# A change to a kernel

A Trainium2 kernel in Tile. Each change is traced through the code before it is run; then its result is given, and at the end why.

## The inputs

The reference program's inputs, by name, type and shape:

~~~text
L0_attn_a_x: float32 [16, 256, 128]
L0_attn_a_Wq: float32 [128, 128]
L0_attn_a_bq: float32 [128]
L0_attn_a_Wk: float32 [128, 128]
L0_attn_a_bk: float32 [128]
L0_attn_a_Wv: float32 [128, 128]
L0_attn_a_bv: float32 [128]
L0_attn_a_Wp: float32 [128, 128]
L0_attn_a_bp: float32 [128]
L0_attn_b_Wq: float32 [128, 128]
L0_attn_b_bq: float32 [128]
L0_attn_b_Wk: float32 [128, 128]
L0_attn_b_bk: float32 [128]
L0_attn_b_Wv: float32 [128, 128]
L0_attn_b_bv: float32 [128]
L0_attn_b_Wo: float32 [128, 128]
L0_attn_b_bo: float32 [128]
L0_attn_b_rel_emb: float32 [257, 8]
L0_ffn_gate_weight: float32 [8, 128]
L0_ffn_w1: float32 [8, 512, 128]
L0_ffn_b1: float32 [8, 512]
L0_ffn_w2: float32 [8, 128, 512]
L0_ffn_b2: float32 [8, 128]
~~~

## The kernel

This version passes the check below. Parts that the changes do not touch are left out, as marked.

~~~python
from contextlib import ExitStack
import numpy as np
import concourse.bass as bass
import concourse.tile as tile
from concourse import mybir
from concourse._compat import with_exitstack
F32 = mybir.dt.float32
I32 = mybir.dt.int32
AF = mybir.ActivationFunctionType
ALU = mybir.AluOpType
AX = mybir.AxisListType
PSUM = bass.MemoryType.PSUM
DRAM = bass.MemoryType.DRAM
P = 128
NB, T, C = 16, 256, 128
NH, DH = 16, 8
NG, NJ = 4, 4
NTILE = NB * T // P
NE, HID = 8, 512
NHC = HID // P
TOPK = 4 * 128 * 6
NLOG = NB * T * NE
NEED = float(NLOG - TOPK + 1)
CH = 512
NCHUNK = NB * T // CH
EARLY = 2 * NE
SCALE = DH**-0.5
EPS = 1e-5
MAXREL = 128
QB = 8
NQB = T // QB
NU = NQB // 4
STRIP = T + (NQB - 1) * QB
CONSTS = {}
def _consts():
    p = np.arange(P)
    parts = {
        "ident": np.eye(P),
        "mask": p[:, None] // DH % DH == np.arange(DH)[None, :],
    }
    at = 0
    for name, a in parts.items():
        CONSTS[name] = (at, at + a.shape[1])
        at += a.shape[1]
    return np.concatenate([a.astype(np.float32) for a in parts.values()], axis=1)
_CONSTS = _consts()
VECS = {
    "a_bq": NG, "a_bk": NG, "a_bv": 1, "b_bq": 1, "b_bk": 1, "b_bv": 1,
    "gw": NE, "b1": NE * NHC, "b2": NE,
}
HEAD = _CONSTS.shape[1] + sum(VECS.values())
@with_exitstack
def hybrid_kernel(ctx: ExitStack, tc: tile.TileContext, io):
    nc = tc.nc
    cpool = ctx.enter_context(tc.tile_pool(name="cpool", bufs=1))
    small = ctx.enter_context(tc.tile_pool(name="small", bufs=4))
    dpool = ctx.enter_context(tc.tile_pool(name="dpool", bufs=2, space=DRAM))
    def load(name, shape, queue, src=None):
        t = cpool.tile(shape, F32, tag=name, name=name)
        queue.dma_start(t, io[name] if src is None else src)
        return t
    xr = io["x"].rearrange("(b t p) c -> b p t c", b=NB, p=P)
    outr = io["out"].rearrange("(b t p) c -> b p t c", b=NB, p=P)
    xs = [load("x0", [P, T // P, C], nc.sync, xr[0])]
    head = load("head", [P, HEAD], nc.scalar)
    a_w = load("a_w", [P, 4, C], nc.sync)
    for b in range(1, NB):
        xs.append(load(f"x{b}", [P, T // P, C], nc.sync, xr[b]))
    a_bp = load("a_bp", [P, C], nc.scalar, io["a_bp"].partition_broadcast(P))
    b_bo = load("b_bo", [P, C], nc.scalar, io["b_bo"].partition_broadcast(P))
    b_w = load("b_w", [P, 4, C], nc.sync)
    w1 = load("w1", [P, NE * HID], nc.sync)
    w2 = load("w2", [P, NE * NHC, C], nc.sync)
    wa = {n: a_w[:, i, :] for i, n in enumerate("qkvp")}
    wb = {n: b_w[:, i, :] for i, n in enumerate("qkvo")}
    def const(name):
        lo, hi = CONSTS[name]
        return head[:, lo:hi]
    at, vecs = _CONSTS.shape[1], {}
    for n, width in VECS.items():
        vecs[n] = head[:, at : at + width]
        at += width
    a_bq, a_bk, a_bv, b_bq, b_bk, b_bv, gw, b1, b2 = (vecs[n] for n in VECS)
    ident = const("ident")
    power = cpool.tile([P, T // P], F32, tag="power", name="power")
    nc.gpsimd.memset(power, -0.5)
    ones = cpool.tile([P, P], F32, tag="ones", name="ones")
    xn2 = [cpool.tile([P, CH], F32, tag=f"xn2_{i}", name=f"xn2_{i}") for i in range(NCHUNK)]
    logits = cpool.tile([P, NTILE, NE], F32, tag="logits", name="logits")
    def evac(dst, src, on_act):
        if on_act:
            nc.scalar.copy(dst, src)
        else:
            nc.vector.tensor_copy(dst, src)
    def normalise(b):
        n = T // P
        stats = small.tile([P, n, 6], F32, tag="stats", name=f"stats{b}")
        mv = small.tile([P, n, 2], F32, tag="mv", name=f"mv{b}")
# ... lines 99 to 101 left out
        ve = small.tile([P, n], F32, tag="ve", name=f"ve{b}")
        rstd = small.tile([P, n], F32, tag="rstd", name=f"rstd{b}")
        nc.gpsimd.tensor_scalar(ve, mv[:, :, 1], EPS, None, ALU.add)
        nc.gpsimd.tensor_tensor(rstd, ve, power, ALU.pow)
        xn = small.tile([P, n, C], F32, tag="xn", name=f"xn{b}")
# ... lines 107 to 112 left out
    def layernorm(b, dst, psum, mb=1):
        xn = normalise(b)
        yield
        yield from channels(xn, dst, psum, mb)
    def channels(xn, dst, psum, mb):
        pt = psum.tile([P, T], F32, tag="m", name="lnT", bufs=mb)
        for t in range(T // P):
            nc.tensor.transpose(pt[:, t * P : (t + 1) * P], xn[:, t, :], ident)
        nc.vector.tensor_copy(dst, pt)
        yield
    def gate_logits(b, psum, mb=1):
        half = b % 2
        dst = xn2[b // 2][:, half * T : (half + 1) * T]
        yield from layernorm(b, dst, psum, mb)
        pl = psum.tile([P, T // P, NE], F32, tag="m", name=f"pl{b}", bufs=mb)
        for t in range(T // P):
            nc.tensor.matmul(
                pl[:, t, :], dst[:, t * P : (t + 1) * P], gw, start=True, stop=True
            )
        nc.vector.tensor_copy(logits[:, b * 2 : b * 2 + 2, :], pl)
        yield
    def attention_a(place, filling):
        with ExitStack() as st:
            wpool = st.enter_context(tc.tile_pool(name="a_w", bufs=1))
            pool = st.enter_context(tc.tile_pool(name="a_2", bufs=2))
            work = st.enter_context(tc.tile_pool(name="a_3", bufs=3))
            psum = st.enter_context(tc.tile_pool(name="a_ps", bufs=1, space=PSUM))
            wT = {}
            for n in "qk":
                wT[n] = wpool.tile([P, NG, NJ, 32], F32, tag=f"w{n}", name=f"w{n}")
                nc.gpsimd.memset(wT[n], 0.0)
            nms = []
            for i in range(4):
                nm = wpool.tile([P, 2, NJ, 32], F32, tag=f"nm{i}", name=f"a_nm{i}")
# ... lines 147 to 149 left out
            for i in range(3):
                va = wpool.tile([P, 2, NH, 32], F32, tag=f"va{i}", name=f"a_va{i}")
# ... lines 152 to 156 left out
            for n in "qkvp":
                w = wa[n]
                alpha = small.tile([P, 1], F32, tag="alpha", name=f"alpha_{n}")
# ... lines 160 to 163 left out
                s = pool.tile([P, C], F32, tag="sgn", name=f"sgn_{n}")
# ... lines 165 to 169 left out
                pt = psum.tile([P, C], F32, tag="m", name=f"wT_{n}", bufs=2)
                nc.tensor.transpose(pt, s, ident)
                if n in "vp":
                    wT[n] = wpool.tile([P, C], F32, tag=f"w{n}", name=f"w{n}")
# ... lines 174 to 180 left out
            bq = wpool.tile([P, NG], F32, tag="bqs", name="bqs")
            nc.vector.tensor_scalar(bq, a_bq, SCALE, None, ALU.mult)
            q, k, va, xnT, qaug, probs, heads, ys, yTs = ({} for _ in range(9))
            def half_bank(name):
                return psum.tile([P, T], F32, tag="m", name=name, bufs=2)
            def channels(b, pt):
                for t in range(2):
                    nc.tensor.transpose(pt[:, t * P : (t + 1) * P], xns[b][:, t, :], ident)
                yield
                xnT[b] = pool.tile([P, T], F32, tag="xnT", name=f"a_xnT{b}")
                nc.vector.tensor_copy(xnT[b], pt)
            def project(b, n, half):
                dst, bias = (q, bq) if n == "q" else (k, a_bk)
                if not half:
                    dst[b] = work.tile([P, NG, T], F32, tag=f"{n}s", name=f"a_{n}s{b}")
                pp = psum.tile([P, 2, T], F32, tag="m", name=f"a_p{n}{b}_{half}", bufs=2)
# ... lines 197 to 208 left out
            def project_v(b):
                pv = psum.tile([P, 2, C], F32, tag="m", name=f"a_pv{b}", bufs=2)
                for t in range(2):
                    nc.tensor.matmul(
                        pv[:, t, :], xnT[b][:, t * P : (t + 1) * P], wT["v"],
                        start=True, stop=True,
                    )
                yield
                va[b] = vas[b % 3]
                nc.scalar.copy(
                    va[b][:, :, :, 0:DH], pv.rearrange("p t (h d) -> p t h d", d=DH)
                )
            def scores(G, j):
                b, g = divmod(G, NG)
                rows = slice(32 * j, 32 * j + 32)
                sc = psum.tile([P, 2, T], F32, tag="s", name=f"a_s{G}_{j}", bufs=3)
                for t in range(2):
                    nc.tensor.matmul(
                        sc[:, t, :], q[b][rows, g, t * P : (t + 1) * P], k[b][rows, g, :],
                        start=True, stop=True,
                    )
                    yield
                nc.vector.tensor_reduce(
                    nms[G % 4][:, :, j, 0:1].rearrange("p t o -> p (t o)"),
                    sc, AX.X, ALU.max, negate=True,
                )
            def maxima(G, pm):
                b, g = divmod(G, NG)
                for t in range(2):
                    nc.tensor.transpose(
                        pm[:, t * P : (t + 1) * P],
                        nms[G % 4][:, t].rearrange("p j e -> p (j e)"), ident,
                    )
                yield
                qaug[G] = work.tile([P, T], F32, tag="qa", name=f"a_qa{G}")
                nc.vector.tensor_tensor(qaug[G], q[b][:, g, :], pm, ALU.add)
            def exponentials(G, j):
                b, g = divmod(G, NG)
                rows = slice(32 * j, 32 * j + 32)
                sc = psum.tile([P, 2, T], F32, tag="t", name=f"a_t{G}_{j}", bufs=3)
# ... lines 249 to 254 left out
                pT = work.tile([P, 2, T], F32, tag="pT", name=f"a_pT{G}_{j}", bufs=14)
                nc.scalar.activation(pT, sc, AF.Exp)
                probs[G, j] = pT
            def values(b, half):
                po = psum.tile([P, 2, T], F32, tag="m", name=f"a_o{b}_{half}", bufs=2)
                for i in range(2):
                    g = 2 * half + i
                    for t in range(2):
                        for j in range(NJ):
                            nc.tensor.matmul(
                                po[32 * j : 32 * j + 32, i, :], va[b][:, t, NJ * g + j, :],
                                probs[b * NG + g, j][:, t, :], start=t == 0, stop=t == 1,
                            )
                if not half:
                    heads[b] = work.tile([P, NG, T], F32, tag="oT", name=f"a_oT{b}")
                nc.scalar.copy(heads[b][:, 2 * half : 2 * half + 2, :], po)
            def tokens(b, t):
                if not t:
                    ys[b] = work.tile([P, 2, NH, DH], F32, tag="y", name=f"a_y{b}")
                po = psum.tile([P, NH, 32], F32, tag="m", name=f"a_oq{b}_{t}", bufs=2)
                for g in range(NG):
                    nc.tensor.transpose(
                        po[:, NJ * g : NJ * g + NJ, :].rearrange("p h e -> p (h e)"),
                        heads[b][:, g, t * P : (t + 1) * P], ident,
                    )
                yield
                rs = small.tile([P, NH], F32, tag="rs", name=f"a_rs{b}_{t}")
                nc.vector.reciprocal(rs, po[:, :, DH])
                nc.vector.tensor_tensor(
                    ys[b][:, t], po[:, :, 0:DH],
                    rs.unsqueeze(2).to_broadcast([P, NH, DH]), ALU.mult,
                )
            def turn_back(b, py):
                for t in range(2):
                    nc.tensor.transpose(
                        py[:, t * P : (t + 1) * P],
                        ys[b][:, t].rearrange("p h d -> p (h d)"), ident,
                    )
                yield
                yTs[b] = work.tile([P, T], F32, tag="yT", name=f"a_yT{b}")
                nc.vector.tensor_scalar(yTs[b], py, a_bv, None, ALU.add)
                nc.gpsimd.tensor_tensor(
                    xs[b], xs[b], a_bp.unsqueeze(1).to_broadcast([P, 2, C]), ALU.add
                )
            def project_out(b, pp):
                for t in range(2):
                    nc.tensor.matmul(
                        pp[:, t * P : (t + 1) * P], yTs[b][:, t * P : (t + 1) * P],
                        wT["p"], start=True, stop=True,
                    )
                yield
                nc.vector.tensor_tensor(
                    xs[b], xs[b], pp.rearrange("p (t c) -> p t c", c=C), ALU.add
                )
                xns[b] = normalise(b)
            def gate_channels(b, pt):
                dst = xn2[b // 2][:, b % 2 * T : (b % 2 + 1) * T]
                for t in range(2):
                    nc.tensor.transpose(pt[:, t * P : (t + 1) * P], xns[b][:, t, :], ident)
                yield
                nc.vector.tensor_copy(dst, pt)
            def gate(b, pl):
                pl = pl[:, 0 : 2 * NE].rearrange("p (t e) -> p t e", e=NE)
                for t in range(2):
                    at = b % 2 * T + t * P
                    nc.tensor.matmul(
                        pl[:, t, :], xn2[b // 2][:, at : at + P], gw, start=True, stop=True
                    )
                yield
                nc.vector.tensor_copy(logits[:, b * 2 : b * 2 + 2, :], pl)
            def together(*parts):
                parts = list(parts)
                while parts:
                    parts = [g for g in parts if next(g, parts) is None]
            def of(b):
                return 0 <= b < NB
# ... lines 331 to 338 left out
            for i in range(NG * (NB + 3)):
                b = i // NG
                for half in range(2):
# ... lines 342 to 352 left out
                    if i >= n + 2 and len(own) < 20:
                        own.append(next(filling))
                    if slot == 1 and of(b - 1):
                        values(b - 1, 0)
                    if slot == 5 and of(b - 1):
                        values(b - 1, 1)
                    if not half:
                        bank = psum.tile([P, 2, T], F32, tag="m", name=f"a_m{i}", bufs=2)
                        parts = []
                        if 1 <= i < n + 1:
                            parts.append(maxima(i - 1, bank[:, 0]))
                        piece, of_batch = (
                            (gate_channels, b - 3), (turn_back, b - 2), (project_out, b - 2),
                            (gate, b - 3),
                        )[slot // 2]
                        if of(of_batch):
                            parts.append(piece(of_batch, bank[:, 1]))
                        together(*parts)
                    if of(b + 1):
# ... lines 372 to 378 left out
                        if slot == 6:
                            together(project_v(b + 1))
                    if slot == 5 and of(b + 2):
                        xns[b + 2] = normalise(b + 2)
                    if slot == 7 and of(b - 1):
                        for t in range(2):
                            together(tokens(b - 1, t))
    def attention_b(outer):
        wpool = outer.enter_context(tc.tile_pool(name="b_w", bufs=1))
        pools = [outer.enter_context(tc.tile_pool(name="b_1", bufs=1))]
        half = T - 1
        ext = wpool.tile([DH, 2 * T - 1], F32, tag="ext", name="ext")
        lo = half - MAXREL
        mid = 2 * MAXREL + 1
        nc.sync.dma_start(ext[:, lo : lo + mid], io["relT"])
        nc.vector.tensor_copy(ext[:, 0:lo], ext[:, lo : lo + 1].to_broadcast([DH, lo]))
        nc.vector.tensor_copy(
            ext[:, lo + mid :],
            ext[:, lo + mid - 1 : lo + mid].to_broadcast([DH, 2 * T - 1 - lo - mid]),
        )
        strip = wpool.tile([P, STRIP], F32, tag="strip", name="strip")
        for i in range(P // DH):
            at = QB - 1 - i % QB
            nc.sync.dma_start(strip[DH * i : DH * (i + 1), :], ext[:, at : at + STRIP])
        vas = []
        for i in range(2):
            va = wpool.tile([P, 2, NH, 32], F32, tag=f"va{i}", name=f"b_va{i}")
            nc.gpsimd.memset(va, 0.0)
            nc.gpsimd.memset(va[:, :, :, DH : DH + 1], 1.0)
            vas.append(va)
        mask = const("mask")
        batch, probs, turned, heads, ys = {}, {}, {}, {}, {}
        def prologue(b):
            xnT = wpool.tile([P, T], F32, tag="xnT", name=f"b_xnT{b}", bufs=2)
            xn = normalise(b)
            yield
            yield from channels(xn, xnT, *banks[-1])
            pool = pools[b % 2]
            pq = banks[-1][0].tile([P, 2, T], F32, tag="m", name=f"b_pqk{b}", bufs=banks[-1][1])
            for i, n in enumerate("qk"):
                nc.tensor.matmul(pq[:, i, :], wb[n], xnT, start=True, stop=True)
            qT = pool.tile([P, QB, NQB], F32, tag="qT", name=f"b_qT{b}")
            qv = qT.rearrange("p q n -> p n q")
            nc.vector.tensor_scalar(
                qv, pq[:, 0, :].rearrange("p (n q) -> p n q", q=QB),
                b_bq, SCALE, ALU.add, ALU.mult,
            )
            kT = pool.tile([P, T], F32, tag="kT", name=f"b_kT{b}")
            nc.scalar.activation(kT, pq[:, 1, :], AF.Identity, bias=b_bk, scale=1.0)
            qs = dpool.tile([P, QB, NQB], F32, tag="qs", name=f"b_qs{b}")
            nc.sync.dma_start(qs, qT)
            z = pool.tile([P, DH, NQB], F32, tag="z", name=f"b_z{b}")
            for r in range(2):
                for q in range(QB):
                    at = 64 * r + DH * q
                    nc.sync.dma_start(
                        z[at : at + DH],
                        qs[64 * r : 64 * r + 64, q].rearrange("(h d) n -> d h n", d=DH),
                    )
            qd = pool.tile([P, NQB, DH, QB], F32, tag="qd", name=f"b_qd{b}")
            qb_ = pool.tile([P, NQB, DH, QB], F32, tag="qb", name=f"b_qb{b}")
            nh = NQB // 2
            full = [P, nh, DH, QB]
            for n in range(0, NQB, nh):
                nc.gpsimd.tensor_tensor(
                    qd[:, n : n + nh],
                    qv[:, n : n + nh].unsqueeze(2).to_broadcast(full),
                    mask.unsqueeze(1).unsqueeze(3).to_broadcast(full),
                    ALU.mult,
                )
            zv = z.rearrange("p h n -> p n h")
            for n in range(0, NQB, nh):
                nc.gpsimd.tensor_tensor(
                    qb_[:, n : n + nh],
                    zv[:, n : n + nh].unsqueeze(3).to_broadcast(full),
                    mask.unsqueeze(1).unsqueeze(1).to_broadcast(full),
                    ALU.mult,
                )
            va = vas[b % 2]
            batch[b] = (qd, qb_, kT, va)
            yield
            pv = banks[-1][0].tile([P, 2, C], F32, tag="m", name=f"b_pv{b}", bufs=banks[-1][1])
            for t in range(2):
                nc.tensor.matmul(
                    pv[:, t, :], xnT[:, t * P : (t + 1) * P], wb["v"],
                    start=True, stop=True,
                )
            nc.scalar.copy(
                va[:, :, :, 0:DH], pv.rearrange("p t (h d) -> p t h d", d=DH)
            )
            yield
        started = []
        def begin(psum):
            def pieces():
                first, second = prologue(0), prologue(1)
                next(first)
                yield
                next(first)
                next(second)
                yield
                next(first)
                yield
                next(first)
                next(second)
                started.append(second)
                yield
            if not begun:
                banks.append((psum, 2))
                begun.append(pieces())
            return begun[0]
        begun, banks = [], []
        def run(place, filling):
            with ExitStack() as st:
                main(st, place, filling)
        def main(st, place, filling):
            pools.append(st.enter_context(tc.tile_pool(name="b_2", bufs=1)))
            pool = st.enter_context(tc.tile_pool(name="b_4", bufs=2))
            work = st.enter_context(tc.tile_pool(name="b_3", bufs=3))
            psum = st.enter_context(tc.tile_pool(name="b_ps", bufs=1, space=PSUM))
            banks.append((psum, 4))
            def scores(U):
                b, i = divmod(U, NU)
                qd, qb_, kT, _ = batch[b]
                sc = [
                    psum.tile([P, 2, T], F32, tag="s", name=f"b_s{U}_{r}", bufs=4)
                    for r in range(2)
                ]
                for u in range(2):
                    for rel in range(2):
                        for r in range(2):
                            rows = slice(64 * r, 64 * r + 64)
                            for c in range(2):
                                n = 4 * i + 2 * u + c
                                u0 = STRIP - T - QB * n
                                nc.tensor.matmul(
                                    sc[r][64 * c : 64 * c + 64, u, :],
                                    (qb_ if rel else qd)[rows, n].rearrange(
                                        "p h q -> p (h q)"
                                    ),
                                    strip[rows, u0 : u0 + T] if rel else kT[rows, :],
                                    start=not rel, stop=bool(rel),
                                )
                probs[U] = []
                for r in range(2):
                    nm = small.tile([P, 2], F32, tag="nm", name=f"b_nm{U}_{r}", bufs=8)
                    nc.vector.tensor_reduce(nm, sc[r], AX.X, ALU.max, negate=True)
                    pr = work.tile([P, 2, T], F32, tag="pr", name=f"b_pr{U}_{r}", bufs=8)
                    for u in range(2):
                        nc.scalar.activation(
                            pr[:, u, :], sc[r][:, u, :], AF.Exp,
                            bias=nm[:, u : u + 1], scale=1.0,
                        )
                    probs[U].append(pr)
            def turn(U, r):
                half, i = divmod(U, NU // 2)
                if i == 0 and r == 0:
                    turned[half] = [
                        pool.tile(
                            [P, 2, NQB // 4, 2, DH, QB], F32, tag=f"pT{k}",
                            name=f"b_pT{half}_{k}",
                        )
                        for k in range(2)
                    ]
                pr = probs[U][r]
                pt = psum.tile([P, 2, 2, P], F32, tag="m", name=f"b_t{U}_{r}", bufs=4)
                for kt in range(2):
                    for u in range(2):
                        nc.tensor.transpose(
                            pt[:, kt, u], pr[:, u, kt * P : (kt + 1) * P], ident
                        )
                evac(
                    turned[half][r][:, :, 2 * i : 2 * i + 2].rearrange(
                        "p k u c h q -> p k u (c h q)"
                    ),
                    pt, on_act=i % 2 == 1,
                )
            def values(b, t):
                va = batch[b][3]
                po = psum.tile([P, NG, P], F32, tag="m", name=f"b_o{b}_{t}", bufs=4)
                for g in range(NG):
                    for kt in range(2):
                        for j in range(NJ):
                            r, h = divmod(NJ * g + j, DH)
                            nc.tensor.matmul(
                                po[32 * j : 32 * j + 32, g, :], va[:, kt, NJ * g + j, :],
                                turned[2 * b + t][r][:, kt, :, :, h].rearrange(
                                    "p u c q -> p (u c) q"
                                ),
                                start=kt == 0, stop=kt == 1,
                            )
                oT = work.tile([P, NG, P], F32, tag="oT", name=f"b_oT{b}_{t}", bufs=2)
                nc.scalar.copy(oT, po)
                heads[b, t] = oT
            def tokens(b, t):
                if t == 0:
                    ys[b] = work.tile([P, 2, NH, DH], F32, tag="y", name=f"b_y{b}", bufs=2)
                po = psum.tile([P, NH, 32], F32, tag="m", name=f"b_oq{b}_{t}", bufs=4)
                for g in range(NG):
                    nc.tensor.transpose(
                        po[:, NJ * g : NJ * g + NJ, :].rearrange("p h e -> p (h e)"),
                        heads[b, t][:, g, :], ident,
                    )
                rs = small.tile([P, NH], F32, tag="rs", name=f"b_rs{b}_{t}")
                nc.vector.reciprocal(rs, po[:, :, DH])
                nc.vector.tensor_tensor(
                    ys[b][:, t], po[:, :, 0:DH],
                    rs.unsqueeze(2).to_broadcast([P, NH, DH]), ALU.mult,
                )
            def epilogue(b):
                nc.gpsimd.tensor_tensor(
                    xs[b], xs[b], b_bo.unsqueeze(1).to_broadcast([P, 2, C]), ALU.add
                )
                py = psum.tile([P, T], F32, tag="m", name=f"b_py{b}", bufs=4)
                for t in range(2):
                    nc.tensor.transpose(
                        py[:, t * P : (t + 1) * P],
                        ys[b][:, t].rearrange("p h d -> p (h d)"), ident,
                    )
                yT = work.tile([P, T], F32, tag="yT", name=f"b_yT{b}", bufs=2)
                nc.vector.tensor_scalar(yT, py, b_bv, None, ALU.add)
                yield
                pp = psum.tile([P, 2, C], F32, tag="m", name=f"b_pp{b}", bufs=4)
                for t in range(2):
                    nc.tensor.matmul(
                        pp[:, t, :], yT[:, t * P : (t + 1) * P], wb["o"],
                        start=True, stop=True,
                    )
                nc.vector.tensor_tensor(xs[b], xs[b], pp, ALU.add)
                gate = gate_logits(b, psum, 4)
                next(gate)
                yield
                yield from gate
            st.enter_context(tc.manual_schedule(engines={mybir.EngineType.PE}))
            def advance(g):
                return g is not None and next(g, g) is None
            ahead = started
            per = NU // 2
            background, own = [], []
            for step in range(per * (NB + 2)):
                b, i = divmod(step, per)
                if step < per * NB:
                    for u in range(2):
                        scores(2 * step + u)
                turning = []
                if 1 <= step <= per * NB:
                    turning = [(2 * step - 2 + u, r) for u in range(2) for r in range(2)]
                for U, r in turning[:2]:
                    turn(U, r)
                background = [g for g in background if advance(g)]
                if ahead and i in (0, 1) and not advance(ahead[0]):
                    ahead.pop(0)
                if i == 1 and 0 <= b - 1 < NB:
                    tokens(b - 1, 1)
                    background.append(epilogue(b - 1))
                if i == 2 and b + 2 < NB:
                    ahead = [prologue(b + 2)]
                    advance(ahead[0])
                if i == 3:
                    if ahead:
                        advance(ahead[0])
                    if b < NB:
                        tokens(b, 0)
                for U, r in turning[2:]:
                    turn(U, r)
                if step >= per * NB:
                    place["h"] = (epool, 5, psum, "s", 4)
                    place["y"] = (psum, "s", 4)
                    place["raw"] = (epool, 4)
                    for _ in range(min(4, 20 - len(own))):
                        own.append(next(filling))
                if i == 0 and 0 <= b - 1 < NB:
                    values(b - 1, 1)
                if i == 2 and b < NB:
                    values(b, 0)
        return begin, run
    def h_unit(place, c, e, k):
        pool, bufs, psum, tag, mb = place["h"]
        ph = psum.tile([P, CH], F32, tag=tag, name=f"ph{c}_{e}_{k}", bufs=mb)
        m = e * NHC + k
        nc.tensor.matmul(ph, w1[:, m * P : (m + 1) * P], xn2[c], start=True, stop=True)
        hT = pool.tile([P, CH], F32, tag="hT", name=f"hT{c}_{e}_{k}", bufs=bufs)
        nc.scalar.activation(
            hT, ph, AF.Gelu_apprx_tanh, bias=b1[:, m : m + 1], scale=1.0
        )
        return hT
    def y_unit(place, c, e, hs):
        psum, tag, mb = place["y"]
        py = psum.tile([P, CH], F32, tag=tag, name=f"py{c}_{e}", bufs=mb)
        for k in range(NHC):
            nc.tensor.matmul(
                py, w2[:, e * NHC + k, :], hs[k], start=k == 0, stop=k == NHC - 1
            )
        return py
    def early(place, raw):
        prev = None
        for i in range(EARLY + 1):
            c, e = divmod(i, NE)
            hs = []
            for k in range(NHC):
                if i < EARLY:
                    hs.append(h_unit(place, c, e, k))
                    yield
                if k == 0 and prev is not None:
                    py = y_unit(place, *prev)
                    pool, bufs = place["raw"]
                    y = pool.tile([P, CH], F32, tag="raw", name=f"raw{i}", bufs=bufs)
                    nc.scalar.activation(
                        y, py, AF.Identity, bias=b2[:, prev[1] : prev[1] + 1], scale=1.0
                    )
                    raw.append(y)
                    yield
            prev = (c, e, hs)
    def experts(last, place, raw, filling, middle):
        with ExitStack() as st:
            hpool = st.enter_context(tc.tile_pool(name="f_h", bufs=1))
            pool = st.enter_context(tc.tile_pool(name="f_2", bufs=2))
            psum = st.enter_context(tc.tile_pool(name="f_ps", bufs=1, space=PSUM))
            lf = logits.rearrange("p t e -> p (t e)")
            kth = []
            def count(threshold, name):
                ge = small.tile([P, NTILE * NE], F32, tag="ge", name=f"ge{name}", bufs=2)
                cnt = small.tile([P, 1], F32, tag="cnt", name=f"cnt{name}")
                nc.vector.tensor_scalar(
                    ge, lf, threshold, 0.0, ALU.is_ge, ALU.add, accum_out=cnt
                )
                pc = psum.tile([P, 1], F32, tag="c", name=f"pc{name}")
                nc.tensor.matmul(pc, ones, cnt, start=True, stop=True)
                return pc
            def search():
                pc = count(0.0, "s")
                f = small.tile([P, 1], I32, tag="f", name="f_s")
                nc.vector.tensor_scalar(f, pc, NEED, -1.0, ALU.is_lt, ALU.mult)
                cand = small.tile([P, 1], I32, tag="cand", name="cand_s")
                nc.vector.tensor_scalar(cand, f, 1 << 30, None, ALU.bitwise_xor)
                yield
                for bit in range(30, -1, -1):
                    pc = count(cand.bitcast(F32), bit)
                    d = small.tile([P, 1], I32, tag="d", name=f"d{bit}")
# ... lines 717 to 719 left out
                    if bit:
                        nxt = small.tile([P, 1], I32, tag="cand", name=f"cand{bit}")
# ... lines 722 to 724 left out
                    new = small.tile([P, 1], I32, tag="f", name=f"f{bit}")
# ... lines 726 to 729 left out
            def broadcast_gates(c, e):
                gb = pool.tile([P, CH], F32, tag="gb", name=f"gb{c}_{e}", bufs=7)
                nc.sync.dma_start(
                    gb.rearrange("p (t k) -> p t k", k=P),
                    gd[c * 4 * NE : (c + 1) * 4 * NE, :]
                    .rearrange("(t e) k -> e t k", e=NE)[e]
                    .partition_broadcast(P),
                )
                return gb
            accs = {}
            def gated(c, e, y, bias):
                gb = broadcast_gates(c, e)
                if e == 0:
                    accs[c] = pool.tile([P, CH], F32, tag="acc", name=f"acc{c}", bufs=2)
                    dst = accs[c]
                else:
                    dst = pool.tile([P, CH], F32, tag="gy", name=f"gy{c}_{e}")
# ... lines 747 to 752 left out
            def residual(c):
                pr = psum.tile([P, 4, C], F32, tag="m", name=f"f_pr{c}", bufs=2)
                for t in range(4):
                    nc.tensor.transpose(pr[:, t, :], accs[c][:, t * P : (t + 1) * P], ident)
                for j in range(2):
                    b = 2 * c + j
                    nc.vector.tensor_tensor(
                        xs[b], xs[b], pr[:, 2 * j : 2 * j + 2, :], ALU.add
                    )
                    if last:
                        nc.sync.dma_start(outr[b], xs[b])
# ... lines 764 to 771 left out
            gates = pool.tile([P, NTILE * NE], F32, tag="gates", name="gates", bufs=1)
# ... lines 773 to 775 left out
            gd = dpool.tile([NTILE * NE, P], F32, tag="gd", name="gd")
            for j in range(2):
                pg = psum.tile([P, P], F32, tag="m", name=f"pg{j}", bufs=2)
                nc.tensor.transpose(pg, gates[:, j * P : (j + 1) * P], ident)
                gT = pool.tile([P, P], F32, tag="gT", name=f"gT{j}")
# ... lines 781 to 804 left out
    epool = ctx.enter_context(tc.tile_pool(name="epool", bufs=1))
    def fill():
        place, raw = {}, []
        return place, raw, early(place, raw)
    ahead = fill()
# ... lines 810 to 813 left out
        ahead = fill()
        run(*ahead[::2])
    experts(True, *ahead, None)
def _spread(v, extra):
    out = np.zeros((NJ, 32, NG), np.float32)
    out[:, 0] = extra
    out[:, 1 : 1 + DH] = v.reshape(NG, NJ, DH).transpose(1, 2, 0)
    return out.reshape(P, NG)
def kernel(**inputs):
# ... lines 823 to 850 left out
    for name, v in arrays.items():
        v = np.ascontiguousarray(v)
        sent[f"in_{name}"] = v
        io[name] = nc.dram_tensor(
            f"in_{name}", v.shape, mybir.dt.from_np(v.dtype), kind="ExternalInput"
        ).ap()
    io["out"] = nc.dram_tensor("out_x", (NB * T, C), F32, kind="ExternalOutput").ap()
# ... lines 858 to 862 left out
~~~

## The check

Each version is built for the chip and then run in the instruction-level simulator with its race detector on. The run must end, and the outputs must be finite and agree with the reference within bounds. A version can fail by a data race, a semaphore race, a deadlock, NaN or inf, wrong values, a read of memory that it has not written, or a refusal by the build. The simulator fills memory that was never written with NaN and refuses most reads of bytes that still belong to an earlier tile. Tile gives a tile its slot at its first write; tiles of one tag take their slots in the order in which the code first writes them, while other ready work may be reordered; a deadlock over slots is found when the kernel is built.

## Change 1, to the kernel above

~~~diff
--- before.py
+++ after.py
@@ -30,13 +30,15 @@
 QB = 8
 NQB = T // QB
 NU = NQB // 4
-STRIP = T + (NQB - 1) * QB
+RB = 4
+NRB = T // RB
+STRIP = T + (NRB - 1) * RB
 CONSTS = {}
 def _consts():
     p = np.arange(P)
     parts = {
         "ident": np.eye(P),
-        "mask": p[:, None] // DH % DH == np.arange(DH)[None, :],
+        "mask": p[:, None] // DH % NJ == np.arange(NJ)[None, :],
     }
     at = 0
     for name, a in parts.items():
@@ -398,7 +400,7 @@
         )
         strip = wpool.tile([P, STRIP], F32, tag="strip", name="strip")
         for i in range(P // DH):
-            at = QB - 1 - i % QB
+            at = RB - 1 - i % RB
             nc.sync.dma_start(strip[DH * i : DH * (i + 1), :], ext[:, at : at + STRIP])
         vas = []
         for i in range(2):
@@ -406,6 +408,11 @@
             nc.gpsimd.memset(va, 0.0)
             nc.gpsimd.memset(va[:, :, :, DH : DH + 1], 1.0)
             vas.append(va)
+        def spread_tile(pool, i):
+            t = pool.tile([P, NQB, 2, NJ, 2, RB], F32, tag="qb", name=f"b_qb{i}")
+            nc.gpsimd.memset(t, 0.0)
+            return t
+        qbs = [spread_tile(wpool, 0)]
         mask = const("mask")
         batch, probs, turned, heads, ys = {}, {}, {}, {}, {}
         def prologue(b):
@@ -417,40 +424,40 @@
             pq = banks[-1][0].tile([P, 2, T], F32, tag="m", name=f"b_pqk{b}", bufs=banks[-1][1])
             for i, n in enumerate("qk"):
                 nc.tensor.matmul(pq[:, i, :], wb[n], xnT, start=True, stop=True)
-            qT = pool.tile([P, QB, NQB], F32, tag="qT", name=f"b_qT{b}")
-            qv = qT.rearrange("p q n -> p n q")
+            qT = pool.tile([P, RB, NRB], F32, tag="qT", name=f"b_qT{b}")
             nc.vector.tensor_scalar(
-                qv, pq[:, 0, :].rearrange("p (n q) -> p n q", q=QB),
+                qT.rearrange("p q n -> p n q"),
+                pq[:, 0, :].rearrange("p (n q) -> p n q", q=RB),
                 b_bq, SCALE, ALU.add, ALU.mult,
             )
             kT = pool.tile([P, T], F32, tag="kT", name=f"b_kT{b}")
             nc.scalar.activation(kT, pq[:, 1, :], AF.Identity, bias=b_bk, scale=1.0)
-            qs = dpool.tile([P, QB, NQB], F32, tag="qs", name=f"b_qs{b}")
+            qs = dpool.tile([P, RB, NRB], F32, tag="qs", name=f"b_qs{b}")
             nc.sync.dma_start(qs, qT)
-            z = pool.tile([P, DH, NQB], F32, tag="z", name=f"b_z{b}")
-            for r in range(2):
-                for q in range(QB):
-                    at = 64 * r + DH * q
+            z = pool.tile([P, NJ, NRB], F32, tag="z", name=f"b_z{b}")
+            for r in range(4):
+                for q in range(RB):
+                    at = 32 * r + DH * q
                     nc.sync.dma_start(
                         z[at : at + DH],
-                        qs[64 * r : 64 * r + 64, q].rearrange("(h d) n -> d h n", d=DH),
-                    )
-            qd = pool.tile([P, NQB, DH, QB], F32, tag="qd", name=f"b_qd{b}")
-            qb_ = pool.tile([P, NQB, DH, QB], F32, tag="qb", name=f"b_qb{b}")
-            nh = NQB // 2
-            full = [P, nh, DH, QB]
-            for n in range(0, NQB, nh):
+                        qs[32 * r : 32 * r + 32, q].rearrange("(h d) n -> d h n", d=DH),
+                    )
+            qd = pool.tile([P, NQB, NJ, 2, RB], F32, tag="qd", name=f"b_qd{b}")
+            qb_ = qbs[b % 2]
+            full = [P, NQB, NJ, RB]
+            for f in range(2):
                 nc.gpsimd.tensor_tensor(
-                    qd[:, n : n + nh],
-                    qv[:, n : n + nh].unsqueeze(2).to_broadcast(full),
+                    qd[:, :, :, f],
+                    qT[:, :, f : NRB : 2].rearrange("p q n -> p n q").unsqueeze(2)
+                    .to_broadcast(full),
                     mask.unsqueeze(1).unsqueeze(3).to_broadcast(full),
                     ALU.mult,
                 )
-            zv = z.rearrange("p h n -> p n h")
-            for n in range(0, NQB, nh):
+            for f in range(2):
                 nc.gpsimd.tensor_tensor(
-                    qb_[:, n : n + nh],
-                    zv[:, n : n + nh].unsqueeze(3).to_broadcast(full),
+                    qb_[:, :, f, :, f],
+                    z[:, :, f : NRB : 2].rearrange("p h n -> p n h").unsqueeze(3)
+                    .to_broadcast(full),
                     mask.unsqueeze(1).unsqueeze(1).to_broadcast(full),
                     ALU.mult,
                 )
@@ -479,7 +486,6 @@
                 next(first)
                 yield
                 next(first)
-                next(second)
                 started.append(second)
                 yield
             if not begun:
@@ -495,84 +501,93 @@
             pool = st.enter_context(tc.tile_pool(name="b_4", bufs=2))
             work = st.enter_context(tc.tile_pool(name="b_3", bufs=3))
             psum = st.enter_context(tc.tile_pool(name="b_ps", bufs=1, space=PSUM))
-            banks.append((psum, 4))
+            banks.append((psum, 3))
+            qbs.append(spread_tile(pools[1], 1))
             def scores(U):
-                b, i = divmod(U, NU)
-                qd, qb_, kT, _ = batch[b]
-                sc = [
-                    psum.tile([P, 2, T], F32, tag="s", name=f"b_s{U}_{r}", bufs=4)
-                    for r in range(2)
-                ]
-                for u in range(2):
-                    for rel in range(2):
-                        for r in range(2):
-                            rows = slice(64 * r, 64 * r + 64)
-                            for c in range(2):
-                                n = 4 * i + 2 * u + c
-                                u0 = STRIP - T - QB * n
-                                nc.tensor.matmul(
-                                    sc[r][64 * c : 64 * c + 64, u, :],
-                                    (qb_ if rel else qd)[rows, n].rearrange(
-                                        "p h q -> p (h q)"
-                                    ),
-                                    strip[rows, u0 : u0 + T] if rel else kT[rows, :],
-                                    start=not rel, stop=bool(rel),
-                                )
-                probs[U] = []
-                for r in range(2):
-                    nm = small.tile([P, 2], F32, tag="nm", name=f"b_nm{U}_{r}", bufs=8)
-                    nc.vector.tensor_reduce(nm, sc[r], AX.X, ALU.max, negate=True)
-                    pr = work.tile([P, 2, T], F32, tag="pr", name=f"b_pr{U}_{r}", bufs=8)
-                    for u in range(2):
+                lanes = []
+                if U < total:
+                    sc[U] = [
+                        psum.tile([P, 2, T], F32, tag="s", name=f"b_s{U}_{k}", bufs=5)
+                        for k in range(2)
+                    ]
+                    lanes += [(U, 0), (U, 1)]
+                if U:
+                    lanes += [(U - 1, 2), (U - 1, 3)]
+                for step in range(3):
+                    for c in range(4):
+                        for unit, r in lanes:
+                            b, i = divmod(unit, NU)
+                            qd, qb_, kT, _ = batch[b]
+                            rows, n = slice(32 * r, 32 * r + 32), 4 * i + c
+                            if step:
+                                stationary = qb_[rows, n, step - 1]
+                                u0 = STRIP - T - RB * (2 * n + step - 1)
+                                moving = strip[rows, u0 : u0 + T]
+                            else:
+                                stationary, moving = qd[rows, n], kT[rows, :]
+                            nc.tensor.matmul(
+                                sc[unit][r % 2][32 * c : 32 * c + 32, r // 2, :],
+                                stationary.rearrange("p h f q -> p (h f q)"), moving,
+                                start=step == 0, stop=step == 2,
+                            )
+                if not U:
+                    return
+                probs[U - 1] = []
+                for k, s in enumerate(sc.pop(U - 1)):
+                    nm = small.tile([P, 2], F32, tag="nm", name=f"b_nm{U}_{k}", bufs=8)
+                    nc.vector.tensor_reduce(nm, s, AX.X, ALU.max, negate=True)
+                    pr = work.tile([P, 2, T], F32, tag="pr", name=f"b_pr{U}_{k}", bufs=8)
+                    for f in range(2):
                         nc.scalar.activation(
-                            pr[:, u, :], sc[r][:, u, :], AF.Exp,
-                            bias=nm[:, u : u + 1], scale=1.0,
+                            pr[:, f, :], s[:, f, :], AF.Exp,
+                            bias=nm[:, f : f + 1], scale=1.0,
                         )
-                    probs[U].append(pr)
-            def turn(U, r):
+                    probs[U - 1].append(pr)
+            def turn(U, k):
                 half, i = divmod(U, NU // 2)
-                if i == 0 and r == 0:
+                if i == 0 and k == 0:
                     turned[half] = [
                         pool.tile(
-                            [P, 2, NQB // 4, 2, DH, QB], F32, tag=f"pT{k}",
-                            name=f"b_pT{half}_{k}",
+                            [P, 2, 2, NU // 2, 4, NJ, QB], F32, tag=f"pT{m}",
+                            name=f"b_pT{half}_{m}",
                         )
-                        for k in range(2)
+                        for m in range(2)
                     ]
-                pr = probs[U][r]
-                pt = psum.tile([P, 2, 2, P], F32, tag="m", name=f"b_t{U}_{r}", bufs=4)
+                pr = probs[U][k]
+                pt = psum.tile([P, 2, 2, P], F32, tag="m", name=f"b_t{U}_{k}", bufs=3)
                 for kt in range(2):
-                    for u in range(2):
+                    for f in range(2):
                         nc.tensor.transpose(
-                            pt[:, kt, u], pr[:, u, kt * P : (kt + 1) * P], ident
+                            pt[:, kt, f], pr[:, f, kt * P : (kt + 1) * P], ident
                         )
                 evac(
-                    turned[half][r][:, :, 2 * i : 2 * i + 2].rearrange(
-                        "p k u c h q -> p k u (c h q)"
-                    ),
-                    pt, on_act=i % 2 == 1,
-                )
-            def values(b, t):
+                    turned[half][k][:, :, :, i].rearrange("p k f c h q -> p (k f) (c h q)"),
+                    pt.rearrange("p k f e -> p (k f) e"),
+                    on_act=k == 1,
+                )
+            def values(b, t, half):
                 va = batch[b][3]
-                po = psum.tile([P, NG, P], F32, tag="m", name=f"b_o{b}_{t}", bufs=4)
-                for g in range(NG):
+                po = psum.tile([P, 2, P], F32, tag="m", name=f"b_o{b}_{t}_{half}", bufs=3)
+                for i in range(2):
+                    g = 2 * half + i
                     for kt in range(2):
                         for j in range(NJ):
-                            r, h = divmod(NJ * g + j, DH)
                             nc.tensor.matmul(
-                                po[32 * j : 32 * j + 32, g, :], va[:, kt, NJ * g + j, :],
-                                turned[2 * b + t][r][:, kt, :, :, h].rearrange(
+                                po[32 * j : 32 * j + 32, i, :], va[:, kt, NJ * g + j, :],
+                                turned[2 * b + t][g % 2][:, kt, g // 2, :, :, j].rearrange(
                                     "p u c q -> p (u c) q"
                                 ),
                                 start=kt == 0, stop=kt == 1,
                             )
-                oT = work.tile([P, NG, P], F32, tag="oT", name=f"b_oT{b}_{t}", bufs=2)
-                nc.scalar.copy(oT, po)
-                heads[b, t] = oT
+                if not half:
+                    heads[b, t] = work.tile(
+                        [P, NG, P], F32, tag="oT", name=f"b_oT{b}_{t}", bufs=2
+                    )
+                nc.scalar.copy(heads[b, t][:, 2 * half : 2 * half + 2], po)
             def tokens(b, t):
                 if t == 0:
                     ys[b] = work.tile([P, 2, NH, DH], F32, tag="y", name=f"b_y{b}", bufs=2)
-                po = psum.tile([P, NH, 32], F32, tag="m", name=f"b_oq{b}_{t}", bufs=4)
+                po = psum.tile([P, NH, 32], F32, tag="m", name=f"b_oq{b}_{t}", bufs=3)
                 for g in range(NG):
                     nc.tensor.transpose(
                         po[:, NJ * g : NJ * g + NJ, :].rearrange("p h e -> p (h e)"),
@@ -584,72 +599,74 @@
                     ys[b][:, t], po[:, :, 0:DH],
                     rs.unsqueeze(2).to_broadcast([P, NH, DH]), ALU.mult,
                 )
-            def epilogue(b):
+            def turn_back(b):
                 nc.gpsimd.tensor_tensor(
                     xs[b], xs[b], b_bo.unsqueeze(1).to_broadcast([P, 2, C]), ALU.add
                 )
-                py = psum.tile([P, T], F32, tag="m", name=f"b_py{b}", bufs=4)
+                py = psum.tile([P, T], F32, tag="m", name=f"b_py{b}", bufs=3)
                 for t in range(2):
                     nc.tensor.transpose(
                         py[:, t * P : (t + 1) * P],
                         ys[b][:, t].rearrange("p h d -> p (h d)"), ident,
                     )
-                yT = work.tile([P, T], F32, tag="yT", name=f"b_yT{b}", bufs=2)
-                nc.vector.tensor_scalar(yT, py, b_bv, None, ALU.add)
-                yield
-                pp = psum.tile([P, 2, C], F32, tag="m", name=f"b_pp{b}", bufs=4)
+                yTs[b] = work.tile([P, T], F32, tag="yT", name=f"b_yT{b}", bufs=2)
+                nc.vector.tensor_scalar(yTs[b], py, b_bv, None, ALU.add)
+            def project_out(b):
+                pp = psum.tile([P, 2, C], F32, tag="m", name=f"b_pp{b}", bufs=3)
                 for t in range(2):
                     nc.tensor.matmul(
-                        pp[:, t, :], yT[:, t * P : (t + 1) * P], wb["o"],
+                        pp[:, t, :], yTs[b][:, t * P : (t + 1) * P], wb["o"],
                         start=True, stop=True,
                     )
                 nc.vector.tensor_tensor(xs[b], xs[b], pp, ALU.add)
-                gate = gate_logits(b, psum, 4)
-                next(gate)
-                yield
-                yield from gate
+                gates[b] = gate_logits(b, psum, 3)
+                next(gates[b])
+            def gate(b):
+                next(gates[b])
+            def ahead(b):
+                next(coming[b])
+            sc, yTs, gates = {}, {}, {}
+            coming = {1: started[0]}
             st.enter_context(tc.manual_schedule(engines={mybir.EngineType.PE}))
-            def advance(g):
-                return g is not None and next(g, g) is None
-            ahead = started
-            per = NU // 2
-            background, own = [], []
-            for step in range(per * (NB + 2)):
-                b, i = divmod(step, per)
-                if step < per * NB:
-                    for u in range(2):
-                        scores(2 * step + u)
-                turning = []
-                if 1 <= step <= per * NB:
-                    turning = [(2 * step - 2 + u, r) for u in range(2) for r in range(2)]
-                for U, r in turning[:2]:
-                    turn(U, r)
-                background = [g for g in background if advance(g)]
-                if ahead and i in (0, 1) and not advance(ahead[0]):
-                    ahead.pop(0)
-                if i == 1 and 0 <= b - 1 < NB:
-                    tokens(b - 1, 1)
-                    background.append(epilogue(b - 1))
-                if i == 2 and b + 2 < NB:
-                    ahead = [prologue(b + 2)]
-                    advance(ahead[0])
-                if i == 3:
-                    if ahead:
-                        advance(ahead[0])
-                    if b < NB:
-                        tokens(b, 0)
-                for U, r in turning[2:]:
-                    turn(U, r)
-                if step >= per * NB:
-                    place["h"] = (epool, 5, psum, "s", 4)
-                    place["y"] = (psum, "s", 4)
+            total = NB * NU
+            table = [
+                [],
+                [(tokens, -1, 0), (gate, -2)],
+                [(ahead, 1)],
+                [],
+                [(gate, -2)],
+                [(tokens, -1, 1), (ahead, 1)],
+                [(turn_back, -1), (ahead, 2)],
+                [(project_out, -1)],
+            ]
+            columns = {0: (-1, 0, 1), 3: (-1, 1, 0), 4: (-1, 1, 1), 7: (0, 0, 0)}
+            own = []
+            for U in range(total + 2 * NU):
+                b, i = divmod(U, NU)
+                if U <= total:
+                    scores(U)
+                if i == 4 and b + 2 < NB:
+                    coming[b + 2] = prologue(b + 2)
+                    next(coming[b + 2])
+                others = [e for e in table[i] if 0 <= b + e[1] < NB]
+                others = [e for e in others if e[0] is not ahead or b + e[1] > 1]
+                for _ in range(2 - U):
+                    ahead(1)
+                for k in range(2):
+                    if 3 <= U < total + 3:
+                        turn(U - 3, k)
+                    for f, d, *rest in others[k : k + 1]:
+                        f(b + d, *rest)
+                if U > total:
+                    place["h"] = (epool, 5, psum, "s", 5)
+                    place["y"] = (psum, "s", 5)
                     place["raw"] = (epool, 4)
-                    for _ in range(min(4, 20 - len(own))):
+                    for _ in range(min(3, 20 - len(own))):
                         own.append(next(filling))
-                if i == 0 and 0 <= b - 1 < NB:
-                    values(b - 1, 1)
-                if i == 2 and b < NB:
-                    values(b, 0)
+                if i in columns:
+                    d, *rest = columns[i]
+                    if 0 <= b + d < NB:
+                        values(b + d, *rest)
         return begin, run
     def h_unit(place, c, e, k):
         pool, bufs, psum, tag, mb = place["h"]
~~~

### Trace

1. The hunks in order.
- Constants: `RB`=4, `NRB`=64, `STRIP`=508; `mask` goes from 8 columns to 4.
- `strip` loads: `at` = 3 − i%4.
- `spread_tile`: persistent zeroed tile of tag `qb`, [P,32,2,4,2,4], in `wpool`.
- `prologue`: new shapes for `qT`, `qs`, `z`, `qd`; 16 DMAs into `z`; GpSimd writes by parity `f`.
- `begin`: one `next(second)` removed.
- `main`: PSUM `m` 4→3, `s` 4→5; second `qb` tile in `pools[1]`.
- `scores`: 32-row tiles, three-matmul groups, each unit split over two calls.
- `turn`, `values`, `tokens`: new `pT` layout, `values` in halves.
- `epilogue` split in three; schedule driven by `table` and `columns`.

2. Strip bounds and meaning. The largest read of `ext` ends at 3+508 = 511, its width. `u0` = 252 − 4(2n+f) runs from 252 (slice ends at 508) to 0 at n=31, f=1. Partition 32r+8q+d, key k reads `ext` column 3−q+252−4m+k = 255+k−(4m+q). Token 4m+q is the query, so the relative offset is right. The packing of `head` is in `kernel`, left out; the printed offsets all follow `_CONSTS`.

3. Query spreads. `qT[p,q,m]` is token 4m+q. `qd[p,n,h,f,q]` = `qT[p,q,2n+f]`·`mask[p,h]`, and p//8%4 is the head within row group r; f=0,1 fill the whole tile. `z[32r+8q+d,h,m]` holds head 4r+h, dimension d, token 4m+q; r,q in 0..3 cover partitions 0 to 127. `qb_[:, :, f, :, f]` is written; who writes `[:, :, f, :, 1-f]`? `nc.gpsimd.memset(t, 0.0)`, and the tile is never reallocated, so the zeros last. `qbs[1]` is appended at the top of `main`, before `prologue(1)` reaches `qbs[b % 2]`. All operands are SBUF with three free dims, legal for GpSimd.

4. Space. Each `sc` is 2·256·4 = 2048 B, one bank; `s` 5 + `m` 3 = 8 banks. `qb` stays 8 KiB, `qd` falls from 8 to 4 KiB, a `pT` tile is 2·2·4·4·4·8·4 = 8 KiB as before. Nothing grows.

5. Written-bits in `scores`. Lane r writes `sc[unit][r % 2]`, quadrant c, column half r//2. In call U the lanes hit `sc[U][0]`, `sc[U][1]`, `sc[U-1][0]`, `sc[U-1][1]`: four banks. The Trainium skill, PSUM — Partial Sum Buffer, says a starting matmul clears bits, not data, over its bank and written quadrants. Can lane 2's start break lane 0's sum? Lane 0's steps 0 to 2 all finish in call U; lane 2 starts in call U+1, on a closed group, and its own steps 1 and 2 find the bits step 0 set. The four c are separate quadrants. Both halves are written before the reduce on `sc.pop(U - 1)`; `scores(128)` completes unit 127.

6. Row tiles sharing a bank. The same page warns that different row tiles writing one bank and quadrant at once collide. Within a call each row tile has its own bank. Across calls `sc[U][0]` gets row tile 0, then row tile 2. Usually full-array transposes from `turn` lie between. At U=0 and U=1 `ahead(1)` puts full-array work there. At U=2 nothing lies between: `range(0)`, no `turn`, `ahead` filtered. Quadrant 0: last write by tile (0,0) at step 2 of call 2. Call 3 opens with lane (3,0), c=0, on the same tile (0,0), then (3,1), then (2,2). The Trainium skill, TensorE: Matmul & The Clock Gate, says matmuls start and end in program order. Fifteen matmuls follow that write in call 2, and the same array tile is reused before (2,2) starts. The same holds for each c and for rows 1 and 3. The closest pair in one bank, c=3 then c=0, is in different quadrants, five matmuls apart. `lanes += [(U, 0), (U, 1)]` coming first is what separates them.

7. `s` slots. Call U holds two tiles of U−1 and takes two more. The fifth slot serves `sc[U][0]`; `sc[U][1]` needs one of unit U−2, freed by exponentials that depend only on call U−1. No cycle. For U>128 `h_unit` and `y_unit` use `s` with all scores consumed; 15 trips of up to 3 reach the cap of 20.

8. Layout downstream. `pr` of index k has partitions (c,h,f',q) and half f for row group k+2f. `values` reads `turned[..][g % 2][:, kt, g // 2, :, :, j]`, head 4g+j, matching `va[:, kt, NJ * g + j]`. Column 32u+8c+(4f'+q) equals token 8n+4f'+q with n=4i+c. Merges: `(k f)` strides 1024 and 512, `(u c)` strides 128 and 32, both exact. In `po`, each i closes its kt=0,1 groups before the next i starts.

9. Prologue steps. It has four yields: normalise, channels, projections, v. Batch 1: one in `begin`, two at U=0, one at U=1. Batch b+2: normalise at i=4, channels at i=6, projections at i=2 and v at i=5 of the next batch; four, none exhausted. The removed `next(second)` keeps one `xn` slot of four until U=0; the caller of `begin` is left out. Overwrites in program order: `qd`, `kT`, `qb_` of batch b+1 at i=2 replace batch b−1, last read at i=0 by lanes 2 and 3. `va` of b+1 at i=5 replaces b−1, last read by `values(b-1,1,1)` at i=4. `batch[15]` is set at U=114, first read at U=120.

10. Tail of a batch, b=0. Units 0 to 3 turn at U=3 to 6; `values(0,0,0)` at 7, `(0,0,1)` at 8, `tokens(0,0)` at 9. Units 4 to 7 turn at U=7 to 10; values at 11 and 12, `tokens(0,1)` at 13, `turn_back` 14, `project_out` 15, `gate` 17 and 20, giving the three steps of `gate_logits`. `turned[2]` is first written at 11, after `turned[0]`'s last read at 8; `turned[3]` at 15, after 12. `oT` tiles live 7 to 9 and 11 to 13, within 2 slots. `pr` holds about three units, 6 of 8. For b=15: last turn at U=130, `project_out` 135, gates 137 and 140, below 144. Every `m` tile is written and evacuated inside one piece, so 3 slots only stall.

11. Weighing. Indices, bounds, generator counts, slots and banks all close. The riskiest new access is lane 2 or 3 writing a bank that row tile 0 or 1 wrote in the previous call, most exposed between `scores(2)` and `scores(3)`; the line that closes it is `lanes += [(U, 0), (U, 1)]`, which reuses the same array tile first. A bank conflict reported there is the residual risk. The version is expected to pass.

Verdict before the run: it passes the check (chance of passing: 72 in 100).

### Result

The version passed the check. It also gave the right result on a Trainium2 chip.

## Why change 1 passed

A near version failed with a data race:

~~~text
PsumBankConflict: PSUM bank conflict (core 0): PE WRITE(b_s0_0_7092) and the earlier PE WRITE(b_s0_0_7092) both use PSUM bank 0, partitions 0-31, and nothing orders them: the earlier instruction is PE instruction #2719 and engine PE is only synchronized with PE instructions through #2702. PSUM collision: two Tensor Engine matmuls from different row tiles (stationary operands at SBUF partitions 0 and 64, tiling mode 32x32) write the same PSUM bank quadrant (partitions 0-31 and 0-31) without ordering. The PE array runs different row tiles of one tiling mode concurrently; on trn2 this is NRT error 1004 (PSUM_COLLISION) at 4 or more fp32 columns per matmul and silently wrong sums at 1-2 columns. [cut]
~~~

From that version to this one:

~~~diff
--- before.py
+++ after.py
@@ -487,5 +487,4 @@
                 yield
                 next(first)
-                next(second)
                 started.append(second)
                 yield
@@ -652,9 +651,9 @@
                 others = [e for e in table[i] if 0 <= b + e[1] < NB]
                 others = [e for e in others if e[0] is not ahead or b + e[1] > 1]
-                if U < 2:
+                for _ in range(2 - U):
                     ahead(1)
                 for k in range(2):
-                    if (U > 3 or U > 2 - (not k)) and U < total + 3 and (U, k) != (3, 0):
-                        turn(max(U - 3, 0), k)
+                    if 3 <= U < total + 3:
+                        turn(U - 3, k)
                     for f, d, *rest in others[k : k + 1]:
                         f(b + d, *rest)
~~~

The weak place is the score bank: `sc[unit][r % 2]` gets row tile 0 in call U and row tile 2 (SBUF partition 64) in call U+1, in the same quadrants. The message states the rule, and the Trainium skill, PSUM — Partial Sum Buffer, agrees: different row tiles of one tiling mode must not write one bank quadrant unordered. Program order does not count.

The message names `b_s0_0`, the tile written by `scores(0)` and `scores(1)`. In the near version `next(second)` in `begin` had already run the `channels` step of `prologue(1)`. The one `ahead(1)` at U=0 was the projection step: two matmuls needing only weights and an `xnT` copied before `scores(0)`, so any wait there was for work older than those writes. Here `for _ in range(2 - U)` runs `channels` and the projections at U=0. The matmuls into `pq` wait for the VectorE copy into `xnT`, which waits for transposes issued after `scores(0)`, so TensorE is synchronized past those writes.

At U=1 and U=2 no such chain is printed. The likely protection is the `bufs=5` slot wait: `b_s2_1`, the sixth tile, waits for unit 0's reduce and exponentials, which follow `scores(1)`'s writes, and it is first written before lane 2 starts. The kernel before the change gave each row tile its own `sc[r]`.

The trace in hindsight. Right outcome, wrong cause. Step 6 found the risky access but closed it on program order: "is what separates them", said of `lanes += [(U, 0), (U, 1)]`. The shown diff leaves that line unchanged and the near version still conflicted. What orders the writes is a wait through another engine: the `xnT` chain at U=0, likely the `s` slot wait afterwards, which step 7 counted without using. Step 11 repeated that closure and ranked the passage from `scores(2)` to `scores(3)` most exposed; the message names a tile of unit 0. Step 9 gave the removed `next(second)` only an `xn` slot effect. Step 4's "Nothing grows" is false in a small way that did not matter: `strip` goes from 504 to 508 columns. Step 2 left the packing of `head` unchecked, because `kernel` is left out.

To carry over. When matmuls from different row tiles of one tiling mode write one PSUM bank quadrant in successive calls, find the wait or explicit drain that lies between them (such as a wait through another engine: an evacuation or a slot release), above all on the first trips, before pool slots start to recycle. Program order and intervening matmuls do not close it.
